# A change to a kernel

A Trainium2 kernel in Tile for eight cores. Each change is traced through the code before it is run; then its result is given, and at the end why.

## The inputs

From the reference program:

~~~python
kernel_name = 'mk_xattn_ffn_d2_seqx_r4_e7418e'
~~~

The reference program's inputs, by name, type and shape, before any split over the cores:

~~~text
x: bfloat16 [8, 512, 256]
ctx_768: bfloat16 [8, 1024, 192]
L0_xattn_w_q: bfloat16 [256, 1024]
L0_xattn_w_kv: bfloat16 [192, 2048]
L0_xattn_w_out: bfloat16 [1024, 256]
L0_xattn_b_out: bfloat16 [256]
L0_ffn_Wr: bfloat16 [256, 8]
L0_ffn_br: bfloat16 [8]
L0_ffn_W1: bfloat16 [8, 256, 256]
L0_ffn_b1: bfloat16 [8, 256]
L0_ffn_W2: bfloat16 [8, 256, 256]
L0_ffn_b2: bfloat16 [8, 256]
L1_xattn_q_w: bfloat16 [256, 256]
L1_xattn_q_b: bfloat16 [256]
L1_xattn_k_w: bfloat16 [256, 192]
L1_xattn_k_b: bfloat16 [256]
L1_xattn_v_w: bfloat16 [256, 192]
L1_xattn_v_b: bfloat16 [256]
L1_xattn_o_w: bfloat16 [256, 256]
L1_xattn_o_b: bfloat16 [256]
L1_ffn_W_in: bfloat16 [256, 1024]
L1_ffn_b_in: bfloat16 [1024]
L1_ffn_W_out: bfloat16 [1024, 256]
L1_ffn_b_out: bfloat16 [256]
~~~

## The kernel

This version passes the check below. Parts that the changes do not touch are left out, as marked.

~~~python
import concourse.bass as bass
from concourse import mybir
from concourse.masks import make_identity
F32 = mybir.dt.float32
BF = mybir.dt.bfloat16
I32 = mybir.dt.int32
U32 = mybir.dt.uint32
I16 = mybir.dt.int16
AF = mybir.ActivationFunctionType
ALU = mybir.AluOpType
AX = mybir.AxisListType.X
MAGIC = 12582912.0
GROUPS = [list(range(8))]
def input_shard_spec():
    b8 = ("core_a", "core_b", "hbm")
    return {"x": (b8, None, None), "ctx_768": (b8, None, None)}
PE = mybir.EngineType.PE
ACT = mybir.EngineType.Activation
DVE = mybir.EngineType.DVE
def head_of(g, hh, m):
    return 8 * g + (m // 2) * 4 + hh * 2 + m % 2
class Net:
    W_X = 16
    W_H = 14
    def __init__(self, tc, ins, outs, cp, wp, pp):
        self.tc, self.nc, self.ins, self.out = tc, tc.nc, ins, outs[0]
        self.cp, self.wp, self.pp = cp, wp, pp
    def ps(self, shape, dt=F32, name="f"):
        return self.pp.tile(shape, dt, tag="f", name=name, bufs=2)
    def load(self):
        nc, cp, wp, ins = self.nc, self.cp, self.wp, self.ins
        self.ident = cp.tile([128, 128], BF, name="ident")
        make_identity(nc, self.ident[:])
        self.mhalf = cp.tile([128, 1], F32, name="mhalf")
        nc.gpsimd.memset(self.mhalf[:], -0.5)
        self.wz = cp.tile([128, 512], BF, name="wz")
        nc.vector.memset(self.wz[:], 0.0)
        z = cp.tile([128, 1], F32, name="zero1")
        nc.vector.memset(z[:], 0.0)
        z2 = wp.tile([128, 1], F32, name="zero2")
        nc.scalar.activation(z2[:], z[:], AF.Exp)
        self.c = [cp.tile([128, 4, 192], BF, name=f"c_sb{h}") for h in range(2)]
        self.c2 = [cp.tile([128, 4, 2, 64], BF, name=f"c2_{h}") for h in range(2)]
        self.x = [cp.tile([128, 2, 256], BF, name=f"x_sb{b}") for b in range(2)]
# ... lines 45 to 48 left out
        self.wq = [cp.tile([128, 2, 512], BF, name=f"wq{h}", tag=f"wq{h}") for h in range(2)]
        self.wkv0 = [[cp.tile([128, 512], BF, name=f"w{m}0{h}", tag=f"w{m}0{h}") for h in range(2)] for m in range(2)]
        self.wkv1 = [[cp.tile([128, 512], BF, name=f"w{m}1{h}", tag=f"w{m}1{h}") for h in range(2)] for m in range(2)]
        def ldkv(eng, m, h):
            cs = slice(m * 1024 + h * 512, m * 1024 + h * 512 + 512)
            eng.dma_start(out=self.wkv0[m][h][:], in_=wkv[0:128, cs])
            for o in (0, 64):
                eng.dma_start(out=self.wkv1[m][h][o:o + 64, :], in_=wkv[128:192, cs])
# ... lines 57 to 68 left out
        def bcast(name, key):
            t = cp.tile([128, 256], BF, name=name)
            nc.sync.dma_start(out=t[:], in_=ins[key][:].partition_broadcast(128))
            return t
        self.bout0 = bcast("bout0", "L0_xattn_b_out")
        self.wout = cp.tile([128, 8, 256], BF, name="wout", tag="wout")
        nc.sync.dma_start(out=self.wout[:], in_=ins["L0_xattn_w_out"].rearrange("(k p) f -> p k f", p=128))
        self.wr = cp.tile([128, 2, 8], BF, name="wr")
        nc.sync.dma_start(out=self.wr[:], in_=ins["L0_ffn_Wr"].rearrange("(k p) f -> p k f", p=128))
        self.br = cp.tile([1, 8], BF, name="br")
        nc.sync.dma_start(out=self.br[:], in_=ins["L0_ffn_br"][:].unsqueeze(0))
        self.w1nat = {}
        for nm in ("q", "v", "o"):
            n = 256 if nm in "qo" else 192
            t = cp.tile([128, 2, n], BF, name=f"l1{nm}w")
# ... lines 84 to 87 left out
        self.qbp = cp.tile([128, 2], BF, name="qbp")
        self.vbp = cp.tile([128, 2], BF, name="vbp")
# ... lines 90 to 94 left out
        self.win = cp.tile([128, 2, 1024], BF, name="win", tag="win")
        nc.sync.dma_start(out=self.win[:], in_=ins["L1_ffn_W_in"].rearrange("(k p) f -> p k f", p=128))
        self.wo2 = cp.tile([128, 8, 256], BF, name="wo2")
        nc.sync.dma_start(out=self.wo2[:], in_=ins["L1_ffn_W_out"].rearrange("(k p) f -> p k f", p=128))
        self.bin = cp.tile([128, 8], BF, name="bin")
        nc.sync.dma_start(out=self.bin[:], in_=ins["L1_ffn_b_in"][:].rearrange("(t p) -> p t", p=128), allow_slow_non_contiguous=True)
        self.bo2 = bcast("bo2", "L1_ffn_b_out")
    def constants(self):
        nc, cp, wp = self.nc, self.cp, self.wp
        self.identf = cp.tile([128, 128], F32, name="identf")
        nc.gpsimd.tensor_copy(self.identf[:], self.ident[:])
        self.onesr = cp.tile([128, 256], BF, name="onesr")
        nc.gpsimd.memset(self.onesr[:], 0.0)
        nc.gpsimd.memset(self.onesr[0:1, :], 1.0)
        self.ones2 = cp.tile([128, 128], BF, name="ones2")
        nc.gpsimd.memset(self.ones2[:], 0.0)
        nc.gpsimd.memset(self.ones2[0:2, :], 1.0)
        self.onesf = cp.tile([1, 128], F32, name="onesf")
        nc.gpsimd.memset(self.onesf[:], 1.0)
        m8 = wp.tile([128, 8], F32, name="m8")
        nc.vector.tensor_reduce(m8[:], self.ident[:].rearrange("p (s d) -> p s d", d=16), axis=AX, op=ALU.max)
        self.mask = cp.tile([128, 4], F32, name="mask")
        nc.vector.tensor_tensor(self.mask[:], m8[:, 0:4], m8[:, 4:8], op=ALU.add)
        self.b1 = cp.tile([128, 2, 256], BF, name="b1g")
        self.b2 = cp.tile([128, 256], BF, name="b2g")
        nc.gpsimd.memset(self.b1[:], 0.0)
        nc.gpsimd.memset(self.b2[:], 0.0)
        self.wrf = cp.tile([128, 2, 8], F32, name="wrf")
        nc.gpsimd.tensor_copy(self.wrf[:], self.wr[:])
        self.brf = cp.tile([1, 8], F32, name="brf")
        nc.gpsimd.tensor_copy(self.brf[:], self.br[:])
        self.qbf = cp.tile([128, 2], F32, name="qbf")
        self.vbf = cp.tile([128, 2], F32, name="vbf")
        nc.gpsimd.tensor_copy(self.qbf[:], self.qbp[:])
        nc.gpsimd.tensor_copy(self.vbf[:], self.vbp[:])
        self.vbq = cp.tile([128, 256], BF, name="vbq")
        for g in range(2):
            nc.gpsimd.tensor_copy(self.vbq[:, g * 128:(g + 1) * 128].rearrange("p (b a c) -> p b a c", b=2, a=2),
                                  self.vb[:, g * 128:(g + 1) * 128].rearrange("p (a b c) -> p b a c", b=2, a=2))
        self.ao1 = [[cp.tile([128, 4, 2, 16], BF, name=f"ao1_{b}{g}") for g in range(4)] for b in range(2)]
        self.ka = [cp.tile([128, 16, 17], BF, name=f"ka{j}") for j in range(8)]
        for j in range(8):
            nc.gpsimd.memset(self.ka[j][:, :, 16:17], 1.0)
        self.xb = [cp.tile([128, 2, 256], F32, name=f"xb{b}", tag=f"xb{b}") for b in range(2)]
        for b in range(2):
            for i in range(2):
                nc.gpsimd.tensor_tensor(self.xb[b][:, i, :], self.x[b][:, i, :], self.bout0[:], op=ALU.add)
        self.wop = cp.tile([128, 2, 2, 4, 2, 16], BF, name="wop")
        for f in range(2):
            for b in range(2):
                nc.gpsimd.tensor_copy(self.wop[:, f, b].rearrange("p m t d -> p t m d"),
                                      self.w1nat["o"][:, f, b * 128:(b + 1) * 128].rearrange("p (t m d) -> p t m d", t=2, m=4))
    def alloc(self):
        cp = self.cp
        self.xT = [cp.tile([128, 2, 256], BF, name=f"xT{b}") for b in range(2)]
        self.cT0 = cp.tile([128, 1024], BF, name="cT0")
        self.cT1 = cp.tile([128, 1024], BF, name="cT1")
        self.qT = [[cp.tile([128, 256], BF, name=f"qT{h}{b}", tag=f"qT{h}{b}") for b in range(2)] for h in range(8)]
        self.kT = [cp.tile([128, 1024], BF, name=f"kT{h}", tag=f"kT{h}") for h in range(8)]
        self.va = [[cp.tile([128, 4, 4, 65], BF, name=f"va{q}{c}", tag=f"va{q}{c}") for c in range(2)] for q in range(4)]
        for q in range(4):
            for c in range(2):
                self.nc.gpsimd.memset(self.va[q][c][:, :, :, 64:65], 1.0)
        self.den = cp.tile([128, 2, 8, 2, 4], F32, name="den")
        self.ao = [cp.tile([128, 2, 1024], BF, name=f"ao{b}") for b in range(2)]
        self.x1 = [cp.tile([128, 2, 256], F32, name=f"x1{b}", tag=f"x1{b}") for b in range(2)]
        self.x2 = [cp.tile([128, 2, 256], F32, name=f"x2{b}", tag=f"x2{b}") for b in range(2)]
        self.x2b = [cp.tile([128, 2, 256], F32, name=f"x2b{b}") for b in range(2)]
        self.x2T = [cp.tile([128, 2, 256], BF, name=f"x2T{b}") for b in range(2)]
        self.x3T = [cp.tile([128, 2, 256], BF, name=f"x3T{b}") for b in range(2)]
        self.W1 = cp.tile([128, 2, 2, 256], BF, name="W1g")
        self.W2 = cp.tile([128, 2, 2, 256], BF, name="W2g")
        self.qwT = cp.tile([128, 2, 256], BF, name="qwT")
        self.vwT0 = cp.tile([128, 256], BF, name="vwT0")
        self.vwT1 = cp.tile([128, 256], BF, name="vwT1")
        self.owT = cp.tile([128, 2, 256], BF, name="owT")
        self.oT = [[cp.tile([128, 128], BF, name=f"oT{b}{g}") for g in range(4)] for b in range(2)]
        self.x2n = cp.tile([128, 4, 256], F32, name="x2n")
        self.x2d = self.tc.dram_tile([512, 256], F32, name="x2d")
        self.vT = [cp.tile([128, 1024], BF, name=f"vT{g}") for g in range(2)]
        self.q1 = [[cp.tile([128, 4, 256], BF, name=f"q1_{g}{b}") for b in range(2)] for g in range(2)]
    def layernorm(self, xs, outs_):
        nc, wp = self.nc, self.wp
        n = len(xs)
        mv = wp.tile([128, n, 2], F32, name="ln_mv")
        for i, x in enumerate(xs):
            st = wp.tile([128, 6], F32, name="ln_st")
            nc.vector.bn_stats(st[:], x)
            nc.vector.bn_aggr(mv[:, i, :], st[:])
        rs = wp.tile([128, n], F32, name="ln_rs")
        ve = wp.tile([128, n], F32, name="ln_ve")
        nc.gpsimd.tensor_scalar(ve[:], mv[:, :, 1], 1e-5, None, op0=ALU.add)
        nc.gpsimd.tensor_tensor(rs[:], ve[:], self.mhalf[:].to_broadcast([128, n]), op=ALU.pow)
        for i, (x, o) in enumerate(zip(xs, outs_)):
            nc.vector.tensor_scalar(o, x, mv[:, i, 0:1], rs[:, i:i + 1], op0=ALU.subtract, op1=ALU.mult)
        return mv, rs
    def to_T(self, src, dst, nk):
        nc = self.nc
        n = len(src)
        pt = self.ps([128, nk, n * 128], BF, name="trp")
        for i, s in enumerate(src):
            for k in range(nk):
                nc.tensor.transpose(pt[:, k, i * 128:(i + 1) * 128], s[:, k * 128:(k + 1) * 128], self.ident[:])
        nc.vector.tensor_copy(dst, pt[:])
    def ln_x(self, b):
        xn = self.wp.tile([128, 2, 256], BF, name="xn")
        self.layernorm([self.x[b][:, i, :] for i in range(2)], [xn[:, i, :] for i in range(2)])
        self.to_T([xn[:, i, :] for i in range(2)], self.xT[b][:], 2)
    def ctx_T(self):
        nc = self.nc
        for h in range(2):
            for d in range(2):
                nc.vector.tensor_copy(self.c2[h][:, :, d, :], self.c[h][:, :, 128:192])
        for e, dst in ((0, self.cT0), (1, self.cT1)):
            p = self.ps([128, 1024], BF, name="ctp")
            for j in range(8):
                src = self.c[j // 4][:, j % 4, 0:128] if e == 0 else self.c2[j // 4][:, j % 4, :, :].rearrange("p a b -> p (a b)")
                nc.tensor.transpose(p[:, j * 128:(j + 1) * 128], src, self.ident[:])
            if e == 0:
                nc.vector.tensor_copy(dst[:], p[:])
            else:
                nc.scalar.copy(dst[:], p[:])
    def warm(self, n):
        nc = self.nc
        p = self.pp.tile([128, 2, 512], F32, tag="s", name="warm", bufs=2)
        for i in range(n):
            nc.tensor.matmul(p[:, i % 2, :], self.wz[:, 0:128], self.wz[:], start=True, stop=True, skip_group_check=True)
    def l0_q(self, hp, blocks):
        nc = self.nc
        w = self.wq[hp // 4]
        p = self.ps([128, 2, 256], name="qp")
        cs = slice((hp % 4) * 128, (hp % 4) * 128 + 128)
        for b in blocks:
            for k in range(2):
                nc.tensor.matmul(p[:, b, :], w[:, k, cs], self.xT[b][:, k, :], start=k == 0, stop=k == 1, skip_group_check=True)
        for b in blocks:
            nc.vector.tensor_copy(self.qT[hp][b][:], p[:, b, :])
    def pair(self, lhs0, rhs0, lhs1, rhs1, shape, name):
        nc = self.nc
        ps = [self.ps(shape, name=name) for _ in range(2)]
        n = len(lhs0[0])
        for i in range(n):
            for h in range(2):
                o = ps[h][:] if n == 1 else ps[h][:, i, :]
                nc.tensor.matmul(o, lhs1[h][i], rhs1[h][i], start=i == 0, stop=False, skip_group_check=True)
        for i in range(n):
            for h in range(2):
                o = ps[h][:] if n == 1 else ps[h][:, i, :]
                nc.tensor.matmul(o, lhs0[h][i], rhs0[h][i], start=False, stop=True, skip_group_check=True)
        return ps
    def l0_k(self, hp, act=False):
        nc = self.nc
        cs = slice((hp % 4) * 128, (hp % 4) * 128 + 128)
        w0, w1 = self.wkv0[0][hp // 4], self.wkv1[0][hp // 4]
        sl = [slice(0, 512), slice(512, 1024)]
        rs = [slice(0, 64), slice(64, 128)]
        ps = self.pair([[w0[:, cs]]] * 2, [[self.cT0[:, s]] for s in sl],
                       [[w1[r, cs]] for r in rs], [[self.cT1[r, s]] for r, s in zip(rs, sl)], [128, 512], "kp")
        nc.vector.tensor_copy(self.kT[hp][:, sl[0]], ps[0][:])
        if act:
            nc.scalar.copy(self.kT[hp][:, sl[1]], ps[1][:])
        else:
            nc.vector.tensor_copy(self.kT[hp][:, sl[1]], ps[1][:])
    def l0_v(self, q, c):
        nc = self.nc
        cs = slice((q % 2) * 256, (q % 2) * 256 + 256)
        w0, w1 = self.wkv0[1][q // 2], self.wkv1[1][q // 2]
        js = [[slice((4 * c + 2 * h + i) * 128, (4 * c + 2 * h + i + 1) * 128) for i in range(2)] for h in range(2)]
        rs = [slice(0, 64), slice(64, 128)]
        ps = self.pair([[self.cT0[:, j] for j in js[h]] for h in range(2)], [[w0[:, cs]] * 2] * 2,
                       [[self.cT1[rs[h], j] for j in js[h]] for h in range(2)], [[w1[rs[h], cs]] * 2 for h in range(2)],
                       [128, 2, 256], "vp")
        for h in range(2):
            nc.vector.tensor_copy(self.va[q][c][:, 2 * h:2 * h + 2, :, 0:64], ps[h][:].rearrange("p j (h d) -> p j h d", h=4))
    def scores(self, unit, k):
        nc = self.nc
        layer, pr, b = unit
        s = self.pp.tile([128, 2, 2, 256], F32, tag="s", name="sc", bufs=2)
        for jj in range(2):
            js = slice((2 * k + jj) * 128, (2 * k + jj + 1) * 128)
            for hh in range(2):
                r = slice(hh * 64, hh * 64 + 64)
                if layer == 0:
                    kk, qq = self.kT[pr][r, js], self.qT[pr][b][r, :]
                else:
                    kk, qq = self.vT[pr // 4][r, js], self.q1[pr // 4][b][r, pr % 4, :]
                nc.tensor.matmul(s[:, hh, jj, :], kk, qq, start=True, stop=True, skip_group_check=True)
        return s
    def expo(self, unit, s):
        pt = self.wp.tile([128, 2, 2, 256], BF, name="pt", bufs=5)
        self.nc.scalar.activation(pt[:], s[:], AF.Exp, scale=0.125 if unit[0] == 0 else 0.25)
        return pt
    def av(self, unit, k, pt):
        nc, wp = self.nc, self.wp
        layer, pr, b = unit
        dv = 64 if layer == 0 else 16
        if k == 0:
            self.acc = self.pp.tile([128, 2, 512], F32, tag="acc", name="acc", bufs=1)
        acc = self.acc
        w = 2 * (dv + 1)
        for hh in range(2):
            for jj in range(2):
                j = 2 * k + jj
                for t in range(2):
                    for rg in range(2):
                        r = slice(rg * 64, rg * 64 + 64)
                        if layer == 0:
                            v = self.va[pr // 2][j // 4][r, j % 4, (pr % 2) * 2 + hh, :]
                        else:
                            v = self.ka[j][r, (pr // 4) * 8 + hh * 4 + pr % 4, :]
                        o = hh * w + t * (dv + 1)
                        nc.tensor.matmul(acc[:, rg, o:o + dv + 1], pt[r, hh, jj, t * 128:(t + 1) * 128], v,
                                         start=(k == 0 and hh == 0 and jj == 0 and t == 0), stop=k == 3, skip_group_check=True)
        if k < 3:
            return
        a = wp.tile([128, 2 * w], F32, name=f"accs{layer}")
        nc.vector.tensor_copy(a[:], acc[:, 0, 0:2 * w])
        nc.vector.tensor_tensor(a[:], a[:], acc[:, 1, 0:2 * w], op=ALU.add)
        av = a[:].rearrange("p (h t d) -> p t h d", h=2, t=2)
        nc.vector.tensor_copy(self.den[:, layer, pr, :, 2 * b:2 * b + 2], av[:, :, :, dv].rearrange("p t h -> p h t"))
        rc = wp.tile([128, 2, 2, 1], F32, name="rc")
        nc.vector.reciprocal(rc[:], av[:, :, :, dv:dv + 1])
        if layer == 0:
            o = self.ao[b][:, :, pr * 128:(pr + 1) * 128].rearrange("p t (h d) -> p t h d", h=2)
        else:
            g, m = pr // 4, pr % 4
            h0 = head_of(g, 0, m)
            o = self.ao1[b][h0 // 4][:, h0 % 4::2, :, :].rearrange("p h t d -> p t h d")
        nc.vector.tensor_tensor(o, av[:, :, :, 0:dv], rc[:].to_broadcast([128, 2, 2, dv]), op=ALU.mult)
    def post0a(self, b, half):
        if half == 0:
            self.aT = self.wp.tile([128, 8, 256], BF, name="aT", bufs=1)
        self.to_T([self.ao[b][:, i, half * 512:(half + 1) * 512] for i in range(2)], self.aT[:, half * 4:(half + 1) * 4, :], 4)
    def post0b(self, b):
        nc, wp = self.nc, self.wp
        p = self.ps([128, 2, 256], name="op")
        for i in range(2):
            for k in range(8):
                nc.tensor.matmul(p[:, i, :], self.aT[:, k, i * 128:(i + 1) * 128], self.wout[:, k, :], start=k == 0, stop=k == 7, skip_group_check=True)
        nc.vector.tensor_tensor(self.x1[b][:], p[:], self.xb[b][:], op=ALU.add)
        self.xn0 = wp.tile([128, 2, 256], BF, name="xn")
        mv, rs = self.layernorm([self.x1[b][:, i, :] for i in range(2)], [self.xn0[:, i, :] for i in range(2)])
        if b == 0:
            self.xr = wp.tile([1, 256], F32, name="xr")
            nc.vector.tensor_scalar(self.xr[:], self.x1[0][0:1, 0, :], mv[0:1, 0, 0:1], rs[0:1, 0:1], op0=ALU.subtract, op1=ALU.mult)
    def post0c(self, b):
        self.to_T([self.xn0[:, i, :] for i in range(2)], self.x2T[b][:], 2)
    def route0(self):
        nc, wp = self.nc, self.wp
        p = self.ps([128, 2], name="xrp")
        for k in range(2):
            nc.tensor.matmul(p[:, k:k + 1], self.xr[0:1, k * 128:(k + 1) * 128], self.onesf[0:1, 0:1], start=True, stop=True, skip_group_check=True)
        self.xrT = wp.tile([128, 2], F32, name="xrT")
        nc.vector.tensor_copy(self.xrT[:], p[:])
    def route1(self):
        nc, wp, ins = self.nc, self.wp, self.ins
# ... lines 351 to 353 left out
        sc = wp.tile([1, 8], F32, name="rsc")
        nc.vector.tensor_tensor(sc[:], p[:], self.brf[:], op=ALU.add)
        mx = wp.tile([1, 8], F32, name="rmx")
        nc.vector.max(mx[:], sc[:])
        ix = wp.tile([1, 8], U32, name="rix")
        nc.vector.max_index(ix[:], mx[:], sc[:])
        for e in range(2):
            r = nc.sync.value_load(ix[0:1, e:e + 1], min_val=0, max_val=7)
            ds = bass.ds(r, 1)
            nc.sync.dma_start(out=self.W1[:, e, :, :], in_=ins["L0_ffn_W1"][ds].rearrange("o (k p) f -> p (o k) f", p=128))
            nc.sync.dma_start(out=self.b1[0:1, e, :], in_=ins["L0_ffn_b1"][ds])
            nc.sync.dma_start(out=self.W2[:, e, :, :], in_=ins["L0_ffn_W2"][ds].rearrange("o (k p) f -> p (o k) f", p=128))
            nc.sync.dma_start(out=self.b2[e:e + 1, :], in_=ins["L0_ffn_b2"][ds])
    def moe1(self, b):
        nc, wp = self.nc, self.wp
        self.hT = wp.tile([128, 4, 256], BF, name="moeh")
        for e in range(2):
            p = self.ps([128, 2, 256], name="mh")
            for f in range(2):
                o = p[:, f, :]
                fs = slice(f * 128, (f + 1) * 128)
                for k in range(2):
                    nc.tensor.matmul(o, self.W1[:, e, k, fs], self.x2T[b][:, k, :], start=k == 0, stop=False, skip_group_check=True)
                nc.tensor.matmul(o, self.b1[:, e, fs], self.onesr[:], start=False, stop=True, skip_group_check=True)
            nc.scalar.activation(self.hT[:, 2 * e:2 * e + 2, :], p[:], AF.Gelu)
    def moe2(self, b):
        nc, wp = self.nc, self.wp
        p = self.ps([128, 2, 256], name="mo")
        for i in range(2):
            nc.tensor.matmul(p[:, i, :], self.ones2[:], self.b2[:], start=True, stop=False, skip_group_check=True)
            for ef in range(4):
                nc.tensor.matmul(p[:, i, :], self.hT[:, ef, i * 128:(i + 1) * 128], self.W2[:, ef // 2, ef % 2, :], start=False, stop=ef == 3, skip_group_check=True)
        nc.vector.scalar_tensor_tensor(self.x2[b][:], p[:], 0.5, self.x1[b][:], op0=ALU.mult, op1=ALU.add)
        self.xn1 = wp.tile([128, 2, 256], BF, name="xn")
        self.layernorm([self.x2[b][:, i, :] for i in range(2)], [self.xn1[:, i, :] for i in range(2)])
        for i in range(2):
            nc.gpsimd.tensor_tensor(self.x2b[b][:, i, :], self.x2[b][:, i, :], self.ob[:], op=ALU.add)
        dv = self.x2d[:, :].rearrange("(l t m) d -> m l t d", t=4, m=4)
        for m in range(4):
            nc.sync.dma_start(out=dv[m][:, 2 * b:2 * b + 2, :], in_=self.x2b[b][m * 32:m * 32 + 32, :, :])
        if b == 1:
            nc.sync.dma_start(out=self.x2n[:], in_=self.x2d[:, :].rearrange("(g p) d -> p g d", p=128))
    def pre1a(self, b):
        self.to_T([self.xn1[:, i, :] for i in range(2)], self.x3T[b][:], 2)
    def pre1b(self, b):
        nc = self.nc
        p = self.ps([128, 2, 256], name="q1p")
        for g in range(2):
            for k in range(2):
                nc.tensor.matmul(p[:, g, :], self.qwT[:, k, g * 128:(g + 1) * 128], self.x3T[b][:, k, :], start=k == 0, stop=k == 1, skip_group_check=True)
        for g in range(2):
            for m in range(4):
                nc.vector.tensor_scalar(self.q1[g][b][:, m, :], p[:, g, :], self.qbf[:, g:g + 1], self.mask[:, m:m + 1], op0=ALU.add, op1=ALU.mult)
    def l1_wT(self, nm):
        nc = self.nc
        w = self.w1nat[nm]
        p = self.ps([128, 2, 256], BF, name="wtp")
        es = ((0, 0), (1, 128)) if nm == "q" else ((0, 0), (1, 64))
        for e, c0 in es:
            for f in range(2):
                nc.tensor.transpose(p[:, e, f * 128:(f + 1) * 128], w[:, f, c0:c0 + 128], self.ident[:])
        for e in range(2):
            for g in range(2):
                if nm == "q":
                    d, r = self.qwT[:, e, g * 128:(g + 1) * 128], slice(0, 128)
                elif e == 0:
                    d, r = self.vwT0[:, g * 128:(g + 1) * 128], slice(0, 128)
                else:
                    d, r = self.vwT1[64:128, g * 128:(g + 1) * 128], slice(64, 128)
                nc.vector.tensor_copy(d.rearrange("p (b a c) -> p b a c", b=2, a=2),
                                      p[r, e, g * 128:(g + 1) * 128].rearrange("p (a b c) -> p b a c", b=2, a=2))
        if nm == "v":
            nc.sync.dma_start(out=self.vwT1[0:64, :], in_=self.vwT1[64:128, :])
    def l1_vT(self, g):
        nc = self.nc
        cs = slice(g * 128, g * 128 + 128)
        sl = [slice(0, 512), slice(512, 1024)]
        rs = [slice(0, 64), slice(64, 128)]
        ps = self.pair([[self.vwT0[:, cs]]] * 2, [[self.cT0[:, s]] for s in sl],
                       [[self.vwT1[r, cs]] for r in rs], [[self.cT1[r, s]] for r, s in zip(rs, sl)], [128, 512], "v1p")
        for h in range(2):
            nc.vector.tensor_scalar(self.vT[g][:, sl[h]], ps[h][:], self.vbf[:, g:g + 1], None, op0=ALU.add)
    def l1_ka(self, c):
        nc = self.nc
        js = [[slice((4 * c + 2 * h + i) * 128, (4 * c + 2 * h + i + 1) * 128) for i in range(2)] for h in range(2)]
        rs = [slice(0, 64), slice(64, 128)]
        ps = self.pair([[self.cT0[:, j] for j in js[h]] for h in range(2)], [[self.vwT0[:]] * 2] * 2,
                       [[self.cT1[rs[h], j] for j in js[h]] for h in range(2)], [[self.vwT1[rs[h], :]] * 2 for h in range(2)],
                       [128, 2, 256], "k1p")
        for h in range(2):
            for i in range(2):
                nc.vector.tensor_tensor(self.ka[4 * c + 2 * h + i][:, :, 0:16], ps[h][:, i, :].rearrange("p (h d) -> p h d", h=16),
                                        self.vbq[:].rearrange("p (h d) -> p h d", h=16), op=ALU.add)
    def l1_owT(self):
        nc = self.nc
        p = self.ps([128, 2, 256], BF, name="wop_p")
        for f in range(2):
            for b in range(2):
                nc.tensor.transpose(p[:, b, f * 128:(f + 1) * 128], self.wop[:, f, b].rearrange("p m t d -> p (m t d)"), self.ident[:])
        nc.vector.tensor_copy(self.owT[:], p[:])
    def winT_(self, q):
        nc = self.nc
        if q == 0:
            self.winT = [self.cp.tile([128, 4, 256], BF, name=f"winT{i}", tag=f"wq{i}") for i in range(2)]
        p = self.ps([128, 4, 256], BF, name="wip")
        for i in range(4):
            for k in range(2):
                f = q * 4 + i
                nc.tensor.transpose(p[:, i, k * 128:(k + 1) * 128], self.win[:, k, f * 128:(f + 1) * 128], self.ident[:])
        nc.vector.tensor_copy(self.winT[q][:], p[:])
    def wquant(self):
        nc, cp, wp = self.nc, self.cp, self.wp
        self.wamax = cp.tile([128, 2, 8], F32, name="wamax")
        sc = cp.tile([128, 2, 8], F32, name="wsc")
        self.wqi = [cp.tile([128, 2, 256], BF, name=f"wqi{i}", tag=f"w{i // 2}0{i % 2}") for i in range(4)]
        self.wo2q = cp.tile([128, 8, 256], BF, name="wo2q")
        for m in range(2):
# ... lines 471 to 478 left out
            for f in range(8):
                src = self.winT[f // 4][:, f % 4, :] if m == 0 else self.wo2[:, f, :]
                t = wp.tile([128, 256], I16, name="wqt")
# ... lines 482 to 486 left out
        self.winq = [[cp.tile([128, 512], BF, name=f"winq{k}{h}", tag=f"w{k}1{h}") for h in range(2)] for k in range(2)]
        self.binf = cp.tile([128, 8], F32, name="binf")
        nc.gpsimd.tensor_copy(self.binf[:], self.bin[:])
        self.x3, self.xn4, self.x3b = (
            [t[:, i, :] for t in [cp.tile([128, 2, 256], F32, name=f"{nm}{h}", tag=f"{tg}{h}") for h in range(2)] for i in range(2)]
            for nm, tg in (("x3", "x1"), ("xn4", "x2"), ("x3b", "xb")))
        self.am4 = cp.tile([128, 4], F32, name="am4")
    def winq_(self, k):
        nc = self.nc
        p = self.ps([128, 1024], BF, name="wqp")
        for f in range(8):
            nc.tensor.transpose(p[:, f * 128:(f + 1) * 128], self.wqi[f // 2][:, f % 2, k * 128:(k + 1) * 128], self.ident[:])
        for h in range(2):
            nc.vector.tensor_copy(self.winq[k][h][:], p[:, h * 512:(h + 1) * 512])
    def post1a(self, b, g):
        nc = self.nc
        p = self.ps([128, 128], F32, name="o1t")
        for h in range(4):
            for m in range(4):
                r = slice(m * 32, m * 32 + 32)
                nc.tensor.matmul(p[r, h * 32:h * 32 + 32], self.ao1[b][g][r, h, :, :].rearrange("p t d -> p (t d)"), self.ident[r, m * 32:m * 32 + 32],
                                 start=True, stop=True, tile_position=(m * 32, m * 32), skip_group_check=True)
        nc.vector.tensor_copy(self.oT[b][g][:], p[:])
    def post1b(self, g):
        nc, wp = self.nc, self.wp
        p = self.ps([128, 256], name="op1")
        for b in range(2):
            nc.tensor.matmul(p[:], self.oT[b][g][:], self.owT[:, b, :], start=b == 0, stop=b == 1)
        nc.vector.tensor_tensor(self.x3[g], p[:], self.x2n[:, g, :], op=ALU.add)
        self.layernorm([self.x3[g]], [self.xn4[g]])
        nc.vector.tensor_reduce(self.am4[:, g:g + 1], self.xn4[g], axis=AX, op=ALU.max, apply_absolute_value=True)
        nc.gpsimd.tensor_tensor(self.x3b[g], self.x3[g], self.bo2[:], op=ALU.add)
    def gmax(self, am, tag):
        nc, wp, cp, tc = self.nc, self.wp, self.cp, self.tc
        m = wp.tile([128, 1], F32, name="gm_m")
# ... lines 522 to 524 left out
        mine = cp.tile([1, 1], F32, name=f"gm_mine{tag}")
        nc.vector.tensor_reduce(mine[:], p[:], axis=AX, op=ALU.max)
        every = cp.tile([1, 8, 1], F32, name=f"gm_every{tag}")
# ... lines 528 to 533 left out
        g = wp.tile([128, 1], F32, name="gm_g")
        nc.vector.tensor_reduce(g[:], p[:], axis=AX, op=ALU.max)
        nc.vector.tensor_scalar(g[:], g[:], 1e-8, None, op0=ALU.max)
        sc = cp.tile([128, 1], F32, name=f"gm_sc{tag}")
        nc.vector.reciprocal(sc[:], g[:])
        nc.vector.tensor_scalar(sc[:], sc[:], 32767.0, None, op0=ALU.mult)
        inv = cp.tile([128, 1], F32, name=f"gm_inv{tag}")
        nc.vector.tensor_scalar(inv[:], g[:], 1.0 / 32767.0, None, op0=ALU.mult)
        return sc, inv
    def ffn(self):
        nc, wp, cp, tc = self.nc, self.wp, self.cp, self.tc
        self.warm(self.W_X)
        sc, inv = self.gmax(self.am4[:], "x")
        xqT = [cp.tile([128, 2, 256], BF, name=f"xqT{b}") for b in range(2)]
        for b in range(2):
            q = []
            for i in range(2):
                xi = wp.tile([128, 256], I16, name="xi", bufs=4)
                nc.vector.tensor_scalar(xi[:], self.xn4[2 * b + i], sc[:, 0:1], None, op0=ALU.mult)
                xq = wp.tile([128, 256], BF, name=f"xqb{i}")
# ... lines 554 to 556 left out
        sin = cp.tile([128, 8], F32, name="sin")
        nc.vector.tensor_scalar(sin[:], self.wamax[:, 0, :], inv[:, 0:1], None, op0=ALU.mult)
        hid = [cp.tile([128, 512], F32, name=f"hid{f}", tag=f"kT{f}") for f in range(8)]
        hm = cp.tile([128, 8], F32, name="hm")
        for fp in range(4):
            p = self.pp.tile([128, 2, 512], F32, tag="s", name="fp", bufs=2)
# ... lines 563 to 572 left out
        for f in range(8):
            hi = wp.tile([128, 512], I16, name="hi", bufs=4)
# ... lines 575 to 578 left out
            b = cp.tile([128, 512], BF, name=f"hqb{f}", tag=f"va{f // 2}{f % 2}")
# ... lines 580 to 586 left out
        ot = [cp.tile([128, 256], BF, name=f"ot{t}") for t in range(4)]
        every = [cp.tile([128, 8, 256], BF, name=f"every{t}", tag=tg) for t, tg in enumerate(("evA", "evB", "wout", "win"))]
        po = [self.ps([128, 256], name=f"fo{t}") for t in range(2)] + [self.pp.tile([128, 2, 512], F32, tag="s", name="fo_s", bufs=2)[:, t, 0:256] for t in range(2)]
# ... lines 590 to 593 left out
        for t in range(4):
            nc.vector.scalar_tensor_tensor(ot[t][:], po[t], inv[:, 0:1], self.x3b[t], op0=ALU.mult, op1=ALU.add)
            with tc.collective(replica_groups=GROUPS, shared_outs=[every[t][:]], sems=1) as cc:
                (recv,) = cc.sems
                inc = cc.remote_dma_broadcast_einops(every[t][:], ot[t][:], remote_sem=recv, repeat="R p f -> S p R f")
                cc.wait_inc(recv, inc, acquire=[every[t][:]])
            nc.sync.dma_start(out=self.out[:, t * 128:(t + 1) * 128, :].rearrange("r p d -> p r d"), in_=every[t][:])
    def run(self):
        A, B = 0, 1
        with self.tc.manual_schedule(engines={PE, ACT, DVE}):
            self.load()
            self.alloc()
            self.warm(10)
            self.ctx_T()
            self.ln_x(0)
            self.l0_k(0, act=True)
            self.l0_q(0, [A])
            self.ln_x(1)
        self.constants()
        with self.tc.manual_schedule(engines={PE, ACT}):
            self.main()
    def main(self):
        A, B = 0, 1
        units = []
        for hp in range(2):
            units += [(0, hp, A), (0, hp, B)]
        units += [(0, hp, A) for hp in range(2, 8)] + [(0, hp, B) for hp in range(2, 8)]
        units += [(1, p, A) for p in range(8)] + [(1, p, B) for p in range(8)]
        n = 4 * len(units)
        F = {}
        def at(slot, fn, *a, **k):
            F.setdefault(slot, []).append((fn, a, k))
        at(0, self.l0_v, 0, 0)
        at(1, self.l0_q, 0, [B])
        at(1, self.l0_v, 0, 1)
        first = {hp: min(4 * i for i, u in enumerate(units) if u[:2] == (0, hp)) for hp in range(8)}
        q = []
        for hp in range(1, 8):
            if hp % 2 == 0:
                q += [(self.l0_k, hp), (self.l0_q, hp, [A, B]), (self.l0_v, hp // 2, 0), (self.l0_v, hp // 2, 1)]
            else:
                q += [(self.l0_k, hp), (self.l0_q, hp, [A, B])]
        slots = [3, 4] + [6, 7, 9, 11] + [13, 14] + [16, 17, 18, 20] + [21, 22] + [24, 25, 26, 28] + [29, 30]
        for s, it in zip(slots, q):
            at(s, *it)
        at(32, self.l1_wT, "q")
        at(33, self.l1_wT, "v")
        at(34, self.l1_owT)
        a0 = max(4 * i for i, u in enumerate(units) if u[0] == 0 and u[2] == A) + 4
        b0 = max(4 * i for i, u in enumerate(units) if u[0] == 0 and u[2] == B) + 4
        for z, b in ((a0, A), (b0, B)):
            at(z + 2, self.post0a, b, 0)
            at(z + 3, self.post0a, b, 1)
            at(z + 5, self.post0b, b)
            if b == A:
                at(z + 9, self.route0)
                at(z + 10, self.route1)
            at(z + 10, self.post0c, b)
            at(z + 16 if b == A else z + 12, self.moe1, b)
            at(z + 18 if b == A else z + 14, self.moe2, b)
            at(z + 21 if b == A else z + 18, self.pre1a, b)
            at(z + 22 if b == A else z + 20, self.pre1b, b)
        at(a0 + 11, self.l1_vT, 0)
        at(a0 + 12, self.l1_ka, 0)
        at(a0 + 13, self.l1_ka, 1)
# ... lines 659 to 682 left out
        self.ffn()
def kernel(tc, ins, outs):
    with tc.sbuf_pool(name="cp", bufs=1) as cp, tc.sbuf_pool(name="wp", bufs=2) as wp, tc.psum_pool(name="pp", bufs=1) as pp:
        Net(tc, ins, outs, cp, wp, pp).run()
~~~

## The check

Each version is built for the chip and then run in the instruction-level simulator with its race detector on. The run must end, and the outputs must be finite and agree with the reference within bounds. A version can fail by a data race, a semaphore race, a deadlock, NaN or inf, wrong values, a read of memory that it has not written, or a refusal by the build. The simulator fills memory that was never written with NaN and refuses most reads of bytes that still belong to an earlier tile. Tile gives a tile its slot at its first write; tiles of one tag take their slots in the order in which the code first writes them, while other ready work may be reordered; a deadlock over slots is found when the kernel is built.

## Change 1, to the kernel above

~~~diff
--- before.py
+++ after.py
@@ -17,6 +17,7 @@
 PE = mybir.EngineType.PE
 ACT = mybir.EngineType.Activation
 DVE = mybir.EngineType.DVE
+POOL = mybir.EngineType.Pool
 def head_of(g, hh, m):
     return 8 * g + (m // 2) * 4 + hh * 2 + m % 2
 class Net:
@@ -105,10 +106,12 @@
         nc.gpsimd.tensor_copy(self.identf[:], self.ident[:])
         self.onesr = cp.tile([128, 256], BF, name="onesr")
         nc.gpsimd.memset(self.onesr[:], 0.0)
-        nc.gpsimd.memset(self.onesr[0:1, :], 1.0)
+        for r in (0, 64):
+            nc.gpsimd.memset(self.onesr[r:r + 1, :], 1.0)
         self.ones2 = cp.tile([128, 128], BF, name="ones2")
         nc.gpsimd.memset(self.ones2[:], 0.0)
-        nc.gpsimd.memset(self.ones2[0:2, :], 1.0)
+        for r in (0, 64):
+            nc.gpsimd.memset(self.ones2[r:r + 2, :], 1.0)
         self.onesf = cp.tile([1, 128], F32, name="onesf")
         nc.gpsimd.memset(self.onesf[:], 1.0)
         m8 = wp.tile([128, 8], F32, name="m8")
@@ -190,12 +193,15 @@
         return mv, rs
     def to_T(self, src, dst, nk):
         nc = self.nc
-        n = len(src)
-        pt = self.ps([128, nk, n * 128], BF, name="trp")
+        ps = [self.ps([128, nk, 2, 64], BF, name="trp") for _ in range(2)]
         for i, s in enumerate(src):
             for k in range(nk):
-                nc.tensor.transpose(pt[:, k, i * 128:(i + 1) * 128], s[:, k * 128:(k + 1) * 128], self.ident[:])
-        nc.vector.tensor_copy(dst, pt[:])
+                for h in range(2):
+                    r = slice(h * 64, h * 64 + 64)
+                    nc.tensor.transpose(ps[h][:, k, i, :], s[r, k * 128:(k + 1) * 128], self.ident[r, h * 64:h * 64 + 64])
+        dv = dst.rearrange("p k (i h c) -> p k i h c", i=2, h=2)
+        for h in range(2):
+            nc.vector.tensor_copy(dv[:, :, :, h, :], ps[h][:])
     def ln_x(self, b):
         xn = self.wp.tile([128, 2, 256], BF, name="xn")
         self.layernorm([self.x[b][:, i, :] for i in range(2)], [xn[:, i, :] for i in range(2)])
@@ -219,37 +225,41 @@
         p = self.pp.tile([128, 2, 512], F32, tag="s", name="warm", bufs=2)
         for i in range(n):
             nc.tensor.matmul(p[:, i % 2, :], self.wz[:, 0:128], self.wz[:], start=True, stop=True, skip_group_check=True)
+    def mm64(self, outs, items):
+        nc = self.nc
+        lo, hi = slice(0, 64), slice(64, 128)
+        first = True
+        for i, parts in enumerate(items):
+            for n, ((l0, r0), (l1, r1), dup) in enumerate(parts):
+                turns = ((lo, hi),) if dup else ((lo, hi), (hi, lo))
+                for m, (a, b) in enumerate(turns):
+                    last = n == len(parts) - 1 and m == len(turns) - 1
+                    nc.tensor.matmul(outs[0][i], l0[a], r0[a], start=first, stop=last, skip_group_check=True)
+                    nc.tensor.matmul(outs[1][i], l1[b], r1[b], start=first, stop=last, skip_group_check=True)
+                    first = False
     def l0_q(self, hp, blocks):
         nc = self.nc
         w = self.wq[hp // 4]
-        p = self.ps([128, 2, 256], name="qp")
         cs = slice((hp % 4) * 128, (hp % 4) * 128 + 128)
-        for b in blocks:
+        if len(blocks) == 1:
+            b = blocks[0]
+            p = self.ps([128, 256], name="qp")
             for k in range(2):
-                nc.tensor.matmul(p[:, b, :], w[:, k, cs], self.xT[b][:, k, :], start=k == 0, stop=k == 1, skip_group_check=True)
-        for b in blocks:
-            nc.vector.tensor_copy(self.qT[hp][b][:], p[:, b, :])
-    def pair(self, lhs0, rhs0, lhs1, rhs1, shape, name):
-        nc = self.nc
-        ps = [self.ps(shape, name=name) for _ in range(2)]
-        n = len(lhs0[0])
-        for i in range(n):
-            for h in range(2):
-                o = ps[h][:] if n == 1 else ps[h][:, i, :]
-                nc.tensor.matmul(o, lhs1[h][i], rhs1[h][i], start=i == 0, stop=False, skip_group_check=True)
-        for i in range(n):
-            for h in range(2):
-                o = ps[h][:] if n == 1 else ps[h][:, i, :]
-                nc.tensor.matmul(o, lhs0[h][i], rhs0[h][i], start=False, stop=True, skip_group_check=True)
-        return ps
+                nc.tensor.matmul(p[:], w[:, k, cs], self.xT[b][:, k, :], start=k == 0, stop=k == 1)
+            nc.vector.tensor_copy(self.qT[hp][b][:], p[:])
+            return
+        ps = [self.ps([128, 256], name="qp") for _ in range(2)]
+        self.mm64([[p[:]] for p in ps], [[((w[:, k, cs], self.xT[0][:, k, :]), (w[:, k, cs], self.xT[1][:, k, :]), False) for k in range(2)]])
+        for b in range(2):
+            nc.vector.tensor_copy(self.qT[hp][b][:], ps[b][:])
     def l0_k(self, hp, act=False):
         nc = self.nc
         cs = slice((hp % 4) * 128, (hp % 4) * 128 + 128)
         w0, w1 = self.wkv0[0][hp // 4], self.wkv1[0][hp // 4]
         sl = [slice(0, 512), slice(512, 1024)]
-        rs = [slice(0, 64), slice(64, 128)]
-        ps = self.pair([[w0[:, cs]]] * 2, [[self.cT0[:, s]] for s in sl],
-                       [[w1[r, cs]] for r in rs], [[self.cT1[r, s]] for r, s in zip(rs, sl)], [128, 512], "kp")
+        ps = [self.ps([128, 512], name="kp") for _ in range(2)]
+        self.mm64([[p[:]] for p in ps], [[tuple((w0[:, cs], self.cT0[:, c]) for c in sl) + (False,),
+                                          tuple((w1[:, cs], self.cT1[:, c]) for c in sl) + (True,)]])
         nc.vector.tensor_copy(self.kT[hp][:, sl[0]], ps[0][:])
         if act:
             nc.scalar.copy(self.kT[hp][:, sl[1]], ps[1][:])
@@ -260,10 +270,10 @@
         cs = slice((q % 2) * 256, (q % 2) * 256 + 256)
         w0, w1 = self.wkv0[1][q // 2], self.wkv1[1][q // 2]
         js = [[slice((4 * c + 2 * h + i) * 128, (4 * c + 2 * h + i + 1) * 128) for i in range(2)] for h in range(2)]
-        rs = [slice(0, 64), slice(64, 128)]
-        ps = self.pair([[self.cT0[:, j] for j in js[h]] for h in range(2)], [[w0[:, cs]] * 2] * 2,
-                       [[self.cT1[rs[h], j] for j in js[h]] for h in range(2)], [[w1[rs[h], cs]] * 2 for h in range(2)],
-                       [128, 2, 256], "vp")
+        ps = [self.ps([128, 2, 256], name="vp") for _ in range(2)]
+        self.mm64([[p[:, i, :] for i in range(2)] for p in ps],
+                  [[tuple((self.cT0[:, js[h][i]], w0[:, cs]) for h in range(2)) + (False,),
+                    tuple((self.cT1[:, js[h][i]], w1[:, cs]) for h in range(2)) + (True,)] for i in range(2)])
         for h in range(2):
             nc.vector.tensor_copy(self.va[q][c][:, 2 * h:2 * h + 2, :, 0:64], ps[h][:].rearrange("p j (h d) -> p j h d", h=4))
     def scores(self, unit, k):
@@ -308,8 +318,9 @@
         if k < 3:
             return
         a = wp.tile([128, 2 * w], F32, name=f"accs{layer}")
-        nc.vector.tensor_copy(a[:], acc[:, 0, 0:2 * w])
-        nc.vector.tensor_tensor(a[:], a[:], acc[:, 1, 0:2 * w], op=ALU.add)
+        with self.tc.high_priority():
+            nc.vector.tensor_copy(a[:], acc[:, 0, 0:2 * w])
+            nc.vector.tensor_tensor(a[:], a[:], acc[:, 1, 0:2 * w], op=ALU.add)
         av = a[:].rearrange("p (h t d) -> p t h d", h=2, t=2)
         nc.vector.tensor_copy(self.den[:, layer, pr, :, 2 * b:2 * b + 2], av[:, :, :, dv].rearrange("p t h -> p h t"))
         rc = wp.tile([128, 2, 2, 1], F32, name="rc")
@@ -325,13 +336,20 @@
         if half == 0:
             self.aT = self.wp.tile([128, 8, 256], BF, name="aT", bufs=1)
         self.to_T([self.ao[b][:, i, half * 512:(half + 1) * 512] for i in range(2)], self.aT[:, half * 4:(half + 1) * 4, :], 4)
-    def post0b(self, b):
+    def post0b(self, b, part):
         nc, wp = self.nc, self.wp
-        p = self.ps([128, 2, 256], name="op")
+        if part == 0:
+            self.op = [self.ps([128, 256], name="op") for _ in range(2)]
+        lo, hi = slice(0, 64), slice(64, 128)
+        for k in range(4 * part, 4 * part + 4):
+            for a in ((lo, hi), (hi, lo)):
+                for i in range(2):
+                    nc.tensor.matmul(self.op[i][:], self.aT[a[i], k, i * 128:(i + 1) * 128], self.wout[a[i], k, :],
+                                     start=k == 0 and a[0] is lo, stop=k == 7 and a[0] is hi, skip_group_check=True)
+        if part == 0:
+            return
         for i in range(2):
-            for k in range(8):
-                nc.tensor.matmul(p[:, i, :], self.aT[:, k, i * 128:(i + 1) * 128], self.wout[:, k, :], start=k == 0, stop=k == 7, skip_group_check=True)
-        nc.vector.tensor_tensor(self.x1[b][:], p[:], self.xb[b][:], op=ALU.add)
+            nc.vector.tensor_tensor(self.x1[b][:, i, :], self.op[i][:], self.xb[b][:, i, :], op=ALU.add)
         self.xn0 = wp.tile([128, 2, 256], BF, name="xn")
         mv, rs = self.layernorm([self.x1[b][:, i, :] for i in range(2)], [self.xn0[:, i, :] for i in range(2)])
         if b == 0:
@@ -361,29 +379,31 @@
             r = nc.sync.value_load(ix[0:1, e:e + 1], min_val=0, max_val=7)
             ds = bass.ds(r, 1)
             nc.sync.dma_start(out=self.W1[:, e, :, :], in_=ins["L0_ffn_W1"][ds].rearrange("o (k p) f -> p (o k) f", p=128))
-            nc.sync.dma_start(out=self.b1[0:1, e, :], in_=ins["L0_ffn_b1"][ds])
+            for h in (0, 64):
+                nc.sync.dma_start(out=self.b1[h:h + 1, e, :], in_=ins["L0_ffn_b1"][ds])
             nc.sync.dma_start(out=self.W2[:, e, :, :], in_=ins["L0_ffn_W2"][ds].rearrange("o (k p) f -> p (o k) f", p=128))
-            nc.sync.dma_start(out=self.b2[e:e + 1, :], in_=ins["L0_ffn_b2"][ds])
+            for h in (0, 64):
+                nc.sync.dma_start(out=self.b2[h + e:h + e + 1, :], in_=ins["L0_ffn_b2"][ds])
     def moe1(self, b):
         nc, wp = self.nc, self.wp
         self.hT = wp.tile([128, 4, 256], BF, name="moeh")
         for e in range(2):
-            p = self.ps([128, 2, 256], name="mh")
+            ps = [self.ps([128, 256], name="mh") for _ in range(2)]
+            fs = [slice(f * 128, (f + 1) * 128) for f in range(2)]
+            self.mm64([[p[:]] for p in ps],
+                      [[tuple((self.W1[:, e, k, f], self.x2T[b][:, k, :]) for f in fs) + (False,) for k in range(2)]
+                       + [tuple((self.b1[:, e, f], self.onesr[:]) for f in fs) + (True,)]])
             for f in range(2):
-                o = p[:, f, :]
-                fs = slice(f * 128, (f + 1) * 128)
-                for k in range(2):
-                    nc.tensor.matmul(o, self.W1[:, e, k, fs], self.x2T[b][:, k, :], start=k == 0, stop=False, skip_group_check=True)
-                nc.tensor.matmul(o, self.b1[:, e, fs], self.onesr[:], start=False, stop=True, skip_group_check=True)
-            nc.scalar.activation(self.hT[:, 2 * e:2 * e + 2, :], p[:], AF.Gelu)
+                nc.scalar.activation(self.hT[:, 2 * e + f, :], ps[f][:], AF.Gelu)
     def moe2(self, b):
         nc, wp = self.nc, self.wp
-        p = self.ps([128, 2, 256], name="mo")
+        ps = [self.ps([128, 256], name="mo") for _ in range(2)]
+        ts = [slice(i * 128, (i + 1) * 128) for i in range(2)]
+        self.mm64([[p[:]] for p in ps],
+                  [[tuple((self.hT[:, ef, t], self.W2[:, ef // 2, ef % 2, :]) for t in ts) + (False,) for ef in range(4)]
+                   + [((self.ones2[:], self.b2[:]),) * 2 + (True,)]])
         for i in range(2):
-            nc.tensor.matmul(p[:, i, :], self.ones2[:], self.b2[:], start=True, stop=False, skip_group_check=True)
-            for ef in range(4):
-                nc.tensor.matmul(p[:, i, :], self.hT[:, ef, i * 128:(i + 1) * 128], self.W2[:, ef // 2, ef % 2, :], start=False, stop=ef == 3, skip_group_check=True)
-        nc.vector.scalar_tensor_tensor(self.x2[b][:], p[:], 0.5, self.x1[b][:], op0=ALU.mult, op1=ALU.add)
+            nc.vector.scalar_tensor_tensor(self.x2[b][:, i, :], ps[i][:], 0.5, self.x1[b][:, i, :], op0=ALU.mult, op1=ALU.add)
         self.xn1 = wp.tile([128, 2, 256], BF, name="xn")
         self.layernorm([self.x2[b][:, i, :] for i in range(2)], [self.xn1[:, i, :] for i in range(2)])
         for i in range(2):
@@ -397,13 +417,12 @@
         self.to_T([self.xn1[:, i, :] for i in range(2)], self.x3T[b][:], 2)
     def pre1b(self, b):
         nc = self.nc
-        p = self.ps([128, 2, 256], name="q1p")
-        for g in range(2):
-            for k in range(2):
-                nc.tensor.matmul(p[:, g, :], self.qwT[:, k, g * 128:(g + 1) * 128], self.x3T[b][:, k, :], start=k == 0, stop=k == 1, skip_group_check=True)
+        ps = [self.ps([128, 256], name="q1p") for _ in range(2)]
+        gs = [slice(g * 128, (g + 1) * 128) for g in range(2)]
+        self.mm64([[p[:]] for p in ps], [[tuple((self.qwT[:, k, g], self.x3T[b][:, k, :]) for g in gs) + (False,) for k in range(2)]])
         for g in range(2):
             for m in range(4):
-                nc.vector.tensor_scalar(self.q1[g][b][:, m, :], p[:, g, :], self.qbf[:, g:g + 1], self.mask[:, m:m + 1], op0=ALU.add, op1=ALU.mult)
+                nc.vector.tensor_scalar(self.q1[g][b][:, m, :], ps[g][:], self.qbf[:, g:g + 1], self.mask[:, m:m + 1], op0=ALU.add, op1=ALU.mult)
     def l1_wT(self, nm):
         nc = self.nc
         w = self.w1nat[nm]
@@ -428,18 +447,18 @@
         nc = self.nc
         cs = slice(g * 128, g * 128 + 128)
         sl = [slice(0, 512), slice(512, 1024)]
-        rs = [slice(0, 64), slice(64, 128)]
-        ps = self.pair([[self.vwT0[:, cs]]] * 2, [[self.cT0[:, s]] for s in sl],
-                       [[self.vwT1[r, cs]] for r in rs], [[self.cT1[r, s]] for r, s in zip(rs, sl)], [128, 512], "v1p")
+        ps = [self.ps([128, 512], name="v1p") for _ in range(2)]
+        self.mm64([[p[:]] for p in ps], [[tuple((self.vwT0[:, cs], self.cT0[:, c]) for c in sl) + (False,),
+                                          tuple((self.vwT1[:, cs], self.cT1[:, c]) for c in sl) + (True,)]])
         for h in range(2):
             nc.vector.tensor_scalar(self.vT[g][:, sl[h]], ps[h][:], self.vbf[:, g:g + 1], None, op0=ALU.add)
     def l1_ka(self, c):
         nc = self.nc
         js = [[slice((4 * c + 2 * h + i) * 128, (4 * c + 2 * h + i + 1) * 128) for i in range(2)] for h in range(2)]
-        rs = [slice(0, 64), slice(64, 128)]
-        ps = self.pair([[self.cT0[:, j] for j in js[h]] for h in range(2)], [[self.vwT0[:]] * 2] * 2,
-                       [[self.cT1[rs[h], j] for j in js[h]] for h in range(2)], [[self.vwT1[rs[h], :]] * 2 for h in range(2)],
-                       [128, 2, 256], "k1p")
+        ps = [self.ps([128, 2, 256], name="k1p") for _ in range(2)]
+        self.mm64([[p[:, i, :] for i in range(2)] for p in ps],
+                  [[tuple((self.cT0[:, js[h][i]], self.vwT0[:]) for h in range(2)) + (False,),
+                    tuple((self.cT1[:, js[h][i]], self.vwT1[:]) for h in range(2)) + (True,)] for i in range(2)])
         for h in range(2):
             for i in range(2):
                 nc.vector.tensor_tensor(self.ka[4 * c + 2 * h + i][:, :, 0:16], ps[h][:, i, :].rearrange("p (h d) -> p h d", h=16),
@@ -600,7 +619,7 @@
             nc.sync.dma_start(out=self.out[:, t * 128:(t + 1) * 128, :].rearrange("r p d -> p r d"), in_=every[t][:])
     def run(self):
         A, B = 0, 1
-        with self.tc.manual_schedule(engines={PE, ACT, DVE}):
+        with self.tc.manual_schedule(engines={PE, ACT, DVE, POOL}):
             self.load()
             self.alloc()
             self.warm(10)
@@ -609,8 +628,8 @@
             self.l0_k(0, act=True)
             self.l0_q(0, [A])
             self.ln_x(1)
-        self.constants()
-        with self.tc.manual_schedule(engines={PE, ACT}):
+            self.constants()
+        with self.tc.manual_schedule(engines={PE, ACT, POOL}):
             self.main()
     def main(self):
         A, B = 0, 1
@@ -633,7 +652,7 @@
                 q += [(self.l0_k, hp), (self.l0_q, hp, [A, B]), (self.l0_v, hp // 2, 0), (self.l0_v, hp // 2, 1)]
             else:
                 q += [(self.l0_k, hp), (self.l0_q, hp, [A, B])]
-        slots = [3, 4] + [6, 7, 9, 11] + [13, 14] + [16, 17, 18, 20] + [21, 22] + [24, 25, 26, 28] + [29, 30]
+        slots = [3, 4] + [6, 8, 10, 12] + [13, 14] + [16, 17, 19, 20] + [22, 23] + [25, 26, 28, 29] + [31, 32]
         for s, it in zip(slots, q):
             at(s, *it)
         at(32, self.l1_wT, "q")
@@ -644,7 +663,8 @@
         for z, b in ((a0, A), (b0, B)):
             at(z + 2, self.post0a, b, 0)
             at(z + 3, self.post0a, b, 1)
-            at(z + 5, self.post0b, b)
+            at(z + 5, self.post0b, b, 0)
+            at(z + 6, self.post0b, b, 1)
             if b == A:
                 at(z + 9, self.route0)
                 at(z + 10, self.route1)
~~~

### Trace

1. The hunks in order.
- `POOL` names the Pool engine.
- `onesr` and `ones2` gain ones rows at partition 64.
- `to_T` uses two "f" PSUM tiles and 64-row transposes.
- `mm64` replaces `pair`. `l0_q`, `l0_k`, `l0_v`, `moe1`, `moe2`, `pre1b`, `l1_vT` and `l1_ka` call it with two "f" tiles, except the one-block `l0_q`.
- `av` wraps two DVE instructions in `high_priority`.
- `post0b` is cut into two parts that share `self.op`.
- `route1` loads `b1` and `b2` twice.
- `constants` moves under the manual order, and Pool joins both manual orders.
- The projection slots move, and `post0b` takes z+5 and z+6.

2. PSUM space. Tag "f" has bufs=2, and its largest tile, `[128, 512]` F32, is 2048 bytes, one bank. Tag "s" takes 2 x 2 banks and "acc" takes 2. The total of 8 is unchanged. Every new "f" tile is at most 2 KiB: `[128, 256]` F32 is 1 KiB, and the `to_T` tile at nk=4 is 4·2·64·2 = 1024 bytes. Two live tiles occupy two different banks.

3. `to_T`. For i=0, k=0, h=0: input `s[0:64, 0:128]`, identity `ident[0:64, 0:64]`, output `ps[0][:, 0, 0, :]` of `[128, 64]`. For h=1: rows 64:128 with `ident[64:128, 64:128]`, again an identity block on the same partitions. Column c of half h is token i·128 + h·64 + c, which is `(i h c)` in `dst`. For `aT` the slice is `[128, 4, 256]` and 256 = 2·2·64. The dtype stays BF, and runs of 64 pair into aligned words. Row tile h writes only `ps[h]`, so the row tiles use separate banks.

4. `mm64` arithmetic, in `l0_k`. Part 0 is not dup. `outs[0]` gets rows lo and then hi of `w0`/`cT0[:, 0:512]`; `outs[1]` gets hi and then lo over columns 512:1024. Part 1 is dup: `outs[0]` gets lo of `w1`/`cT1`, and `outs[1]` gets hi. `cT1` holds context columns 128:192 twice through `c2`, and `ldkv` writes `wkv1` at o=0 and o=64, so each of the 192 terms counts once. `vwT1[0:64]` is filled by DMA from `[64:128]` in `l1_wT("v")`, slot 33, before `l1_vT` at slot 51.

5. Accumulate bits. `first` turns False only after both `outs` have started, so each bank gets one start. In `l0_v`, item i=1 writes columns 256:512 of the bank with start=False. The start at i=0 cleared the whole bank's bits, so the first write there overwrites and the next adds. The Trainium skill, on PSUM, names this idiom with disjoint columns. In `post0b`, start holds only at k=0 with lo first: i=0 and i=1 each start their own bank. Stop falls on k=7, second turn.

6. Can two row tiles write one bank at once? In `mm64`, M0 is lo into bank 0, M1 is hi into bank 1, M2 is hi into bank 0, and M3 is lo into bank 1. M0 and M2 use disjoint row groups and share a bank, and no semaphore lies between them. The Trainium skill (PSUM) warns that different row tiles may not access one bank at the same time and that software must keep them apart. The old `pair` avoided this, because its second writes used all 128 rows.

7. Follow the timing of step 6. M2 needs row group hi, which M1 occupies. M1 starts no earlier than M0, and both stream the same N (512 in `l0_k`, 256 elsewhere). The Trainium skill on TensorE says matmuls start and end in program order. M2 therefore begins after M1's stream, when M0's equal stream has ended. The same holds for M3 behind M2 on lo against M1. Dup boundary: the last pair is hi to bank 0 and lo to bank 1; next comes lo to bank 0, held behind lo to bank 1, itself issued after hi to bank 0. Item boundary in `l0_v`: lo to bank 0 follows lo to bank 0. The alternation thus separates the writes by occupancy. This is a timing argument, not a semaphore; a detector that demands an explicit order would object. It stays the main doubt.

8. Bias rows. `moe1`: `outs[0]` uses `b1[0:64]` against `onesr[0:64]`, with only row 0 nonzero; `outs[1]` uses rows 64:128, with only row 64 nonzero. `b1` is zeroed whole, then rows 0 and 64 are loaded. `b2` takes rows 0, 1, 64 and 65, against `ones2` rows 0:2 and 64:66. Each bias is counted once, and no operand byte is unwritten. The Gelu output index `2 * e + f` matches `W2[:, ef // 2, ef % 2]`.

9. The evacuations read one PSUM input each: `self.op[i]` with `xb`, `ps[i]` with `x1`. Shapes are `[128, 256]` on both sides. Together i=0,1 cover all of `x1` and `x2` before the layernorm.

10. `post0b` across slots. Both "f" slots stay held from part 0 to part 1. Would another "f" tile on the in-order PE land between them? a0 = 4·9+4 = 40 and b0 = 4·15+4 = 64, so the parts sit at 45/46 and 69/70. Printed "f" users near them: 42, 43, 49, 50, 51, 52, 53, 56, 58, 61, 62; then 66, 67, 74, 76, 78, 82, 84. None falls between. `scores` use "s" and `av` uses "acc". Lines 659 to 682 are left out and may place work at 45 or 69; that is not guessed at.

11. Slot deadlines. hp1: 3, 4 against its first unit at slot 8. hp2: 6 and 8, with v at 10 and 12, against 16. hp3: 13, 14 against 20. hp4: 16, 17, v 19, 20 against 24. hp5: 22, 23 against 28. hp6: 25, 26, v 28, 29 against 32. hp7: 31, 32 against 36. Each precedes its use by three slots or more, and "s" holds only two score tiles, so scores run at most about two ahead. The slot list has 20 entries: 5 odd... the odd heads 1, 3, 5, 7 give 8 and the even heads 2, 4, 6 give 12, which is 20.

12. Pool order. Within the first block, Pool runs the `load` and `alloc` memsets, the `layernorm` pow work, then `constants`, which waits only for DMAs and earlier tiles. In `main`, Pool takes the statistics, `x2b` and `x3b` in code order, the direction PE and ACT already follow. Each printed wait looks back to an earlier instruction, so no printed cycle appears. `wquant`, `gmax` and `ffn` are partly left out, so their Pool work is not settled here.

13. `high_priority` moves only the order of ready DVE work. `acc` has bufs=1, and its next tile still waits for both reads; `accs` keeps two slots. The copy and the add keep their dependency through `a`.

14. Weighing. Arithmetic, bits, shapes, slots and deadlines close on printed lines. The riskiest access is the write of row tile hi into the bank that row tile lo has just written, in `mm64` and `post0b`. The line that closes it is `turns = ((lo, hi),) if dup else ((lo, hi), (hi, lo))`, which puts an equal-length matmul on the same row group in front. If that is not accepted as an order, a PSUM bank conflict would come first; second is a slot cycle around `self.op` through unseen slots. The forecast leans narrowly to a pass.

Verdict before the run: it passes the check (chance of passing: 57 in 100).

### Result

The version failed with a data race.

~~~text
concourse.bass_interp.WorkerRaceCondition: Worker process crashed during simulation: 1 (exit code 1), 2 (exit code 1), 3 (exit code 1), 4 (exit code 1), 5 (exit code 1), 6 (exit code 1), 7 (exit code 1), 8 (exit code 1)
Worker 1 raised bass_rust.PsumBankConflict: PSUM bank conflict (core 0): PE WRITE(kp_336) and the earlier PE WRITE(kp_336) both use PSUM bank 4, partitions 0-31, and nothing orders them: the earlier instruction is PE instruction #70 and engine PE is only synchronized with PE instructions through #68. PSUM collision: two Tensor Engine matmuls from different row tiles (stationary operands at SBUF partitions 0 and 64, tiling mode 64x128) write the same PSUM bank quadrant (partitions 0-127 and 0-127) without ordering. The PE array runs different row tiles of one tiling mode concurrently; on trn2 t [cut]
Prior Instruction I-338 :  PE Matmult wait:S[DVE_88]>=14 out=[dt.float32@kp_336_set:[[512, 128], [1, 512]]] in=[dt.bfloat16@cT0_196_set:[[1024, 64], [1, 512]], dt.bfloat16@w000_126_set:[[512, 64], [1, 128]]] start_tensor_calc=True stop_tensor_calc=False tile_size=(64, 128) tile_position=(0, 0) ldweights=False  layer=timed_kernel
Current Instruction I-340 :  PE Matmult out=[dt.float32@kp_336_set:[[512, 128], [1, 512]]] in=[dt.bfloat16@cT0_196_set+65536:[[1024, 64], [1, 512]], dt.bfloat16@w000_126_set+32768:[[512, 64], [1, 128]]] start_tensor_calc=False stop_tensor_calc=False tile_size=(64, 128) tile_position=(64, 0) ldweights=False  layer=timed_kernel
Prior Instruction Traceback:
File "kernel.py", line 706, in kernel
Net(tc, ins, outs, cp, wp, pp).run()
File "kernel.py", line 628, in run
self.l0_k(0, act=True)
File "kernel.py", line 261, in l0_k
self.mm64([[p[:]] for p in ps], [[tuple((w0[:, cs], self.cT0[:, c]) for c in sl) + (False,),
~~~

## Why change 1 failed

Another version passed the same check. Against the failing version:

~~~diff
--- before.py
+++ after.py
@@ -227,16 +227,19 @@
             nc.tensor.matmul(p[:, i % 2, :], self.wz[:, 0:128], self.wz[:], start=True, stop=True, skip_group_check=True)
     def mm64(self, outs, items):
         nc = self.nc
-        lo, hi = slice(0, 64), slice(64, 128)
         first = True
         for i, parts in enumerate(items):
-            for n, ((l0, r0), (l1, r1), dup) in enumerate(parts):
-                turns = ((lo, hi),) if dup else ((lo, hi), (hi, lo))
-                for m, (a, b) in enumerate(turns):
-                    last = n == len(parts) - 1 and m == len(turns) - 1
-                    nc.tensor.matmul(outs[0][i], l0[a], r0[a], start=first, stop=last, skip_group_check=True)
-                    nc.tensor.matmul(outs[1][i], l1[b], r1[b], start=first, stop=last, skip_group_check=True)
-                    first = False
+            for l, r, dup in ((p[0], p[1], p[2]) for p in parts if p[2]):
+                for h, (lh, rh) in enumerate((l, r)):
+                    rows = slice(h * 64, h * 64 + 64)
+                    nc.tensor.matmul(outs[h][i], lh[rows], rh[rows], start=first, stop=False, skip_group_check=True)
+                first = False
+        begun = not first
+        for i, parts in enumerate(items):
+            full = [p for p in parts if not p[2]]
+            for h in range(2):
+                for n, p in enumerate(full):
+                    nc.tensor.matmul(outs[h][i], p[h][0], p[h][1], start=not begun and i == 0 and n == 0, stop=n == len(full) - 1, skip_group_check=True)
     def l0_q(self, hp, blocks):
         nc = self.nc
         w = self.wq[hp // 4]
@@ -340,12 +343,9 @@
         nc, wp = self.nc, self.wp
         if part == 0:
             self.op = [self.ps([128, 256], name="op") for _ in range(2)]
-        lo, hi = slice(0, 64), slice(64, 128)
-        for k in range(4 * part, 4 * part + 4):
-            for a in ((lo, hi), (hi, lo)):
-                for i in range(2):
-                    nc.tensor.matmul(self.op[i][:], self.aT[a[i], k, i * 128:(i + 1) * 128], self.wout[a[i], k, :],
-                                     start=k == 0 and a[0] is lo, stop=k == 7 and a[0] is hi, skip_group_check=True)
+        for i in range(2):
+            for k in range(4 * part, 4 * part + 4):
+                nc.tensor.matmul(self.op[i][:], self.aT[:, k, i * 128:(i + 1) * 128], self.wout[:, k, :], start=k == 0, stop=k == 7)
         if part == 0:
             return
         for i in range(2):
~~~

The fault is in `mm64`. In `l0_k(0, act=True)` the first part is not dup, so `turns` is `((lo, hi), (hi, lo))`. Turn 0 writes `outs[0][i]` from rows 0 to 63 (I-338, `tile_position=(0, 0)`). Two Tensor instructions later, turn 1 writes the same `kp_336` from rows 64 to 127 (I-340, `tile_position=(64, 0)`). Both have tile size 64x128 and cover the same bank and partitions, and no wait stands between them: the message says PE is synchronized only through #68, while the earlier write is #70.

The deciding rule is in the skill's PSUM page and in the message: different row tiles of one tiling mode may not write one bank quadrant unordered.

The repair issues the dup parts first, each row half to its own `outs[h]`, and then the non-dup parts with all 128 rows, so no bank receives two different 64-row tiles. `post0b`, which had the same alternation, also returns to 128 rows. That removes the access pattern rather than hiding it.

On a chip, the page measured error 1004 or wrong sums for two such writes in flight together. Whether the matmul of equal length in between always keeps them apart is not run and not stated by the skill, so harm is possible but unproven.

The trace in hindsight. Step 6 found the fault and cited the rule; step 7 then dismissed it: "The alternation thus separates the writes by occupancy." It assumed that M2 on hi starts only after M1's stream, and that by then M0 has finished writing. The skill's program order for matmuls is no wait between row tiles: the same TensorE page shows matmuls of different row groups running concurrently, and describes a drain after the stream during which results still reach PSUM. The PSUM page leaves the separation to software. Step 14 repeats the error when it calls the `turns` line the one that closes the risk: that line, with no semaphore, makes the fault, and it was printed.

Step 7 gives the order at the dup boundary correctly, hi to bank 0, lo to bank 1, then lo to bank 0, but clears it by the same argument: it is again a change of row tile in one bank with no wait. Its widths are also wrong: "512 in `l0_k`, 256 elsewhere" misses `l1_vT`, which streams the same 512-column slices of `cT0` and `cT1`.

Step 11 says that each odd head gives 2 items and each even head 4, which does total 20. The second doubt of step 14, `self.op` held across slots, also stands in the passing version, which still allocates it in part 0.

To carry over. When a contraction is split into 64-row matmuls, check that no PSUM bank quadrant receives both row halves without a wait or an explicit drain between them; an equal-length matmul placed in between is not an ordering.
